# A change to a kernel

A Trainium2 kernel in raw Bass. Each change is traced through the code before it is run; then its result is given, and at the end why.

## The kernel

This version passes the check below. Parts that the changes do not touch are left out, as marked.

~~~python
import itertools
import numpy as np
import concourse.bass as bass
from concourse import mybir
from contextlib import ExitStack
F32 = mybir.dt.float32
F32R = mybir.dt.float32r
I32 = mybir.dt.int32
ALU = mybir.AluOpType
ACT = mybir.ActivationFunctionType
AX = mybir.AxisListType
B, T, C, H, D = 4, 512, 288, 16, 18
QT = T // 128
NI = 16
NE = 4
NCH = 9
V1 = D + 1
SCALE = float(D) ** -0.5
EPS = 1e-6
R2 = 98
CW_ = 256 + 3 * 32
BIG = float(2.0 ** 100)
NLT, NHT = 256 + C, 256 + C + 128
NSC = 3 * NHT
PE_NS = {"fc1": 1650, "fc2": 400, "proj": 930, "v": 930, "v2": 930, "qk": 1650, "turnx": 500, "turno": 500,
         "s1": 230, "s2": 450, "av": 230, "no": 500, "rows": 350, "s1b": 1100, "s2b": 1100, "av2": 3600, "rt": 3100}
MID_NS = (3500, 800, 800)
S1_NS = (5000, 400, 2400)
QK_LAND = 12000
BG = 3
TURN_AT = 2
LEAD = 6
W_MID = 4
DEFER = 1
LAG = 2
RING_0 = (0, 1, 2, 3, 4, 5)
RING_A = (0, 1, 7)
RING_B = (0, 1, 4, 5)
RING_B2 = (4, 0, 5, 1)
QK_TILES = [(0, 7, 0, 0, 7 * D), (0, 7, 1, C + 2 * D, 7 * D), (7, 14, 0, 7 * D, 7 * D),
            (7, 14, 1, C + 9 * D, 7 * D), (14, 16, None, 14 * D, 4 * D)]
QK_COLS = [(0, 0, C), (C + 14 * D, C, 2 * D), (C, C + 2 * D, 14 * D)]
PIECES = [(0, e, s) for i in range(4) for e in range(NE) for s in range(3)]
PIECES += [(L, 0, s) for L in range(1, 4) for s in range(3)]
def r(ap):
    return ap.bitcast(F32R)
def view(ap, part, free, dims):
    step = ap.ap[0][0]
    return bass.AP(ap.tensor, ap.offset + part * step + free,
                   [[s * step if isp else s, n] for s, n, isp in dims])
class Waits:
    def __init__(self, e):
        self.e, self.most = e, {}
    def wait_ge(self, sem, count):
        if count > self.most.get(id(sem), 0):
            self.most[id(sem)] = count
            self.e.wait_ge(sem, count)
def plan(full, s_av, s_tn, s_hh, s_fc2, s_vw, s_qw):
    steps = []
    pe = [0]
    def put(*a):
        steps.append(a)
        pe[0] += PE_NS.get(a[0], 0)
# ... lines 64 to 66 left out
    def later(what, step, *a):
        rest[what] = (step, a)
    def next_hf():
        f = hf_n[0] % 2
        hf_n[0] += 1
        settle(("HF", f))
        return f
    def settle(what):
        if what in rest:
            step, a = rest.pop(what)
            step(*a)
    def bank(k):
        settle(k)
        fills[k] += 1
        if in_pair[k]:
            other[k, fills[k] - 1] = (k - 1, in_pair[k])
        return (k, fills[k] - 1)
    def pair(k):
        settle(k)
        settle(k + 1)
        fills[k] += 1
        if fills[k + 1]:
            other[k, fills[k] - 1] = (k + 1, fills[k + 1])
        in_pair[k + 1] = fills[k]
        return (k, fills[k] - 1)
    ring_of, ring_n = [RING_0], [0]
    def ring():
        ring_n[0] += 1
        return bank(ring_of[0][ring_n[0] % len(ring_of[0])])
    jobs = [("ada", 0, 0), ("q", 0), ("v", 0), ("ada", 0, 1), ("ada", 0, 2), ("wg",), ("p", 0)]
    jobs += [("f", k) for k in range(3)]
    k_ = 3
    for i_ in range(NI + 1):
        L_, b_ = i_ // 4, i_ % 4
        if L_ < 3 and b_ == 1:
            jobs += [("ada", L_ + 1, j) for j in range(3)]
        if L_ < 3 and b_ == 2:
            jobs += [("q", L_ + 1), ("v", L_ + 1)]
        if 1 <= i_ <= 4 or (i_ and b_ == 0):
            n_ = min(3 * NE if i_ <= 4 else 3, 4 * NE * 3 + 9 - k_)
            jobs += [("f", k) for k in range(k_, k_ + n_)]
            k_ += n_
        if L_ < 3 and b_ == 3:
            jobs += [("p", L_ + 1)]
    landed, left, n_split = {}, {}, [0]
    st_fill = [0, 0]
    n_st = [0]
    n_loads = {"ada": 3, "q": 9, "v": 3, "p": 3, "wg": 2, "f": 7}
    def ahead():
        k = len(landed)
        if k >= len(jobs) or k >= n_st[0] + 2:
            return
        st_fill[k % 2] += 16 * n_loads[jobs[k][0]]
        landed[k] = st_fill[k % 2]
        put("st", jobs[k], k, left.get(k - 2))
    def stage(key):
        k = n_st[0]
        assert jobs[k] == key, (jobs[k], key)
        if k not in landed:
            ahead()
        n_st[0] += 1
        return k
    w_ready, w_free = {}, {}
    def split(key, dst):
        k = stage(key)
        m = n_split[0]
        n_split[0] += 1
        put("split", key, k, landed[k], m, w_free.get(dst))
        yield
        put("fix", key, k, m)
        left[k] = ("split", m + 1)
        w_ready[key] = m + 1
        yield
        ahead()
        yield
    n_f, f_at, b2_free = [0], [0], {}
    def prep_f():
        n_ = n_f[0]
        k, x = n_ // 3, n_ % 3
        if k >= len(PIECES):
            return
        n_f[0] += 1
        if n_ % NCH == 0:
            put("b2in", k, n_ // NCH)
        if x == 0:
            f_at[0] = stage(("f", k))
        at, m = f_at[0], n_split[0]
        n_split[0] += 1
        put("split", ("f", n_), at, landed[at], m, w_free.get(("F", n_ % NCH)))
        yield
        put("fix", ("f", n_), at, m)
        w_ready["f", n_] = m + 1
        yield
        if x == 2:
            left[at] = ("split", m + 1)
            ahead()
            yield
        if n_ % NCH == 0:
            put("b2", n_ // NCH, b2_free.get(n_ // NCH % 2))
            yield
    gr_ready, mf_ready = {}, {}
    def ada(L):
        for j in range(3):
            k = stage(("ada", L, j))
            for u in range(2):
                bk = ring()
                put("ada", L, j, u, k, landed[k], bk)
                if 2 * j + u in (2, 5):
                    gr_ready[L, (2 * j + u) // 3] = bk
                else:
                    mf_ready[L, (2 * j + u) // 3] = bk
                yield
            left[k] = ("full", bk)
            ahead()
            yield
# ... lines 182 to 185 left out
    def norm(i):
        m = n_norm[0]
        n_norm[0] += 1
        for q in range(QT):
            put("bn", i, q, last_res[i % 4])
            yield
        for it in range(3):
            put("rs", it, m)
            yield
        put("xn", i, m)
        norm_of[i] = m
        yield
    def turn_x(m, slot, L, v, b):
        for c in range(3):
            bk = ring()
            f = next_hf()
            put("turnx", c, slot, m, bk, L, v, b, f, mf_ready[L, v // 2], a_free[slot], hf_free[f])
            n_turn[0] += 1
            hf_free[f] = (s_tn, n_turn[0])
            later(bk[0], put, "turnx_lo", c, slot, bk, v, f, a_free[slot])
            a_ready[slot] = ("tn", n_turn[0])
            yield
            settle(bk[0])
    n_o = [0]
    def turn_o(slot):
        for c in range(3):
            bk = ring()
            put("turno", c, slot, n_ot[0], bk, n_o[0], a_free[slot])
            n_o[0] += 1
            later(bk[0], put, "turno_lo", c, slot, bk, n_o[0])
            a_ready[slot] = ("free", bk)
            yield
            settle(bk[0])
# ... lines 219 to 222 left out
    def qk_in(i, p0, p1, grp):
        qk_n[grp] += 12 * 16
        qk_at[i, grp] = pe[0]
        put("qkin", i, p0, p1, grp, tuple(qw), s2_done[3 if i == 12 else p1 // 2 - 1])
    def proj_qk(i):
        for t in range(5):
# ... lines 229 to 238 left out
            settle(bk[0])
            if t == 1 and i // 4 != 2:
                while s2_at[0] < (i - 1, 3 if i == 12 else 0):
                    yield
                qk_in(i, 0, 2, 0)
            if t == 3 and i // 4 != 2:
                while s2_at[0] < (i - 1, 3 if i == 12 else 1):
                    yield
# ... lines 247 to 257 left out
    def proj_v(i):
        for q in range(QT):
            bk = bank(2 + q)
            put("v", i, q, bk, a_ready[i % 2], w_ready["v", i // 4], v_done[0])
            v_ready[q] = bk
        a_free[i % 2] = bk
        w_free["q"] = w_free["v"] = bk
    m_n, m2_wait, mrow = [0] * 4, [None], {}
    hurry, stream = [False], []
    def s1_step():
        while stream and next(stream[0], "end") == "end":
            stream.pop(0)
    def s1_stream():
        while stream:
            s1_step()
            yield
    def s1_steps(i):
        def rows(g, last):
            bk = ring()
            put("rows", i, g, bk, last, m2_wait[0])
            m_n[g] += 4 * 16
            m2_wait[0] = (g, m_n[g])
            mrow[g] = m_n[g]
            s1_at[0] = (i, g)
# ... lines 282 to 307 left out
    def at_steps(i):
        exps = {}
        def s2(st):
            g, kt = st // 4, st % 4
            exps[st] = []
            for x in range(2):
                bk = pair(2 + 2 * x)
                put("s2", i, st, x, bk, mrow[g], pb_free[st % 3])
                exps[st].append(bk)
            s1_step()
            if kt == 3:
                s2_done[g] = bk
                s2_at[0] = (i, g)
        def av(st):
            g, kt = st // 4, st % 4
            if kt == 0:
# ... lines 324 to 333 left out
        def norm_o(g):
            bk = ring()
            put("no", i, g, acc[g], bk)
            os_free[0] = bk
            return bk
        acc = {}
        for st in range(17):
# ... lines 341 to 359 left out
    def stack_in2(i, landed_out):
        for blk in range(2):
            while s2_at[0] < (i - 1, 2 * blk + 1 if i % 4 else 3):
                yield
            put("stk2", i, blk, landed_out, s2_done[2 * blk + 1 if i % 4 else 3])
            qk_n[blk] += 6 * 16 + (32 if i % 4 == 0 else 0)
        qkd_free[i % 2] = tuple(qk_n)
# ... lines 367 to 392 left out
        def av2(rr, exps):
            bk = ring()
            put("av2", i, rr, bk, exps, vr[0], pb_free[2] if rr == 0 else None)
            pb_free[rr % 2] = (full[bk[0]], bk[1] + 1)
            if rr % 2:
                sw[rr // 2] += 16
                put("scr", i, rr // 2, bk)
            return bk
# ... lines 401 to 428 left out
    def gates(i, g):
        bk = bank(6 + g)
        put("gates", i, g, bk, gr_ready[i // 4, g], gb_free[g])
        gb_ready[g] = bk
    def residual(i, q, bk, g, e_=None):
        put("res", i, q, bk, g, gb_ready[g], n_res[0], e_)
        n_res[0] += 1
        last_res[i % 4] = n_res[0]
        gb_free[g] = bk
    def project(i, q):
        bk = ring()
        a = (i + 1) % 2
        put("proj", i, q, bk, a_ready[a], w_ready["p", i // 4])
        a_free[a] = bk
        w_free["p"] = bk
        return bk
# ... lines 445 to 460 left out
    def step_bg(n):
        while n > 0 and bg:
            if next(bg[0], "end") == "end":
                bg.pop(0)
            else:
                n -= 1
    def background():
        while True:
            step_bg(1)
            yield
    back = background()
    n_fc, n_f1, n_f2 = [0], [0], [0]
    def ffn_steps(i):
        L = i // 4
# ... lines 475 to 536 left out
    def drain(gen):
        for _ in gen:
            pass
    def weave(main, sides):
        last = [pe[0]] * len(sides)
        for _ in main:
            for n, (side, gap) in enumerate(sides):
                if pe[0] - last[n] >= gap:
                    next(side, None)
                    last[n] = pe[0]
    def pre(i):
        yield from turn_x(norm_of[i], i % 2, i // 4, 0, i % 4)
        yield from proj_qk(i)
    def mid(i):
        L, b = i // 4, i % 4
# ... lines 552 to 558 left out
        for _ in range(W_MID):
# ... lines 560 to 567 left out
    for _ in range(3):
# ... lines 569 to 584 left out
    for i in range(NI + 1):
        L, b = i // 4, i % 4
        if i < NI:
            nxt = pre(i + 1) if i + 1 < NI else iter(())
            if i == 0:
                nxt = itertools.chain(norm(1), nxt)
            if i + 1 < NI and (i + 1) // 4 != 2:
                stream.append(s1_steps(i + 1))
            ring_of[0] = RING_0 if L == 2 else RING_A
# ... lines 594 to 596 left out
            for n, turned in enumerate(at if L == 2 else at_steps(i)):
                if L == 2 or n >= TURN_AT and not turned:
                    next(nxt, None)
                step_bg(1)
# ... lines 601 to 615 left out
        ring_of[0] = RING_0 if i == 0 else RING_B2 if (i + 1) // 4 == 2 else RING_B
        if b == 1 and L < 3:
            bg.append(ada(L + 1))
        if b == 2 and L < 3:
            bg += [split(("q", L + 1), "q"), split(("v", L + 1), "v")]
        kind = 0 if i - 1 < 4 else 2 if (i + 1) // 4 == 2 else 1
# ... lines 622 to 627 left out
        step_bg(1000)
        if b == 3 and L < 3:
            bg.append(split(("p", L + 1), "p"))
        if i > 12:
            put("out", (i - 1) % 4, n_res[0])
    return steps, other
def build(nc, x_in, cond, layers, gate_w, out):
    ctx = ExitStack()
    with ctx:
        def sb(name, shape):
            return ctx.enter_context(nc.sbuf_tensor(name, shape, F32))
        def sem(name):
            return ctx.enter_context(nc.semaphore(name))
        X = sb("X", [128, B * QT, C])
        A = [sb(f"A{n}", [128, 5, T]) for n in range(2)]
        WQ = sb("WQ", [128, 3, 2 * C])
        WQL = sb("WQL", [128, 2, 2 * C])
        WV = sb("WV", [128, 3, C])
        WVL = sb("WVL", [128, 2, C])
        WP = sb("WP", [128, 3, C])
        WPL = sb("WPL", [128, 2, C])
        FH = sb("FH", [128, NCH * NHT])
        FL = sb("FL", [128, NCH * NLT])
        ST = [sb(f"ST{n}", [128, NSC]) for n in range(2)]
        B2 = [sb(f"B2{n}", [2, C]) for n in range(2)]
        B2S = sb("B2S", [2, C])
        HF = [sb(f"HF{n}", [128, T]) for n in range(2)]
        HH = [sb(f"HH{n}", [128, 2, T]) for n in range(3)]
        QS = sb("QS", [128, 8, T])
        KS = sb("KS", [128, 8, T])
        VT = sb("VT", [128, QT, H * V1 + 13])
        PB = [sb(f"PB{n}", [128, 4, T]) for n in range(3)]
        OT = sb("OT", [128, QT, CW_])
        XN = sb("XN", [128, QT, CW_])
        TM = [sb(f"TM{n}", [128, C]) for n in range(2)]
        GB = sb("GB", [128, 2, C])
        GR = sb("GR", [36, 2, C])
        MF = [sb(f"MF{n}", [128, 4, 3, 4]) for n in range(2)]
        ID = sb("ID", [128, 128])
        ON = sb("ON", [2, 128])
        CT = sb("CT", [128, 3, 4])
        SL = sb("SL", [128, 3, 4])
        BN = sb("BN", [128, QT, 6])
        MV = sb("MV", [128, QT, 2])
        RS = sb("RS", [128, QT])
        NB = sb("NB", [128, QT])
        VV = sb("VV", [128, 2, QT])
        OS = sb("OS", [128, T])
        MX = [sb(f"MX{n}", [128, 16]) for n in range(2)]
        M2 = sb("M2", [128, 2, 128])
        RD = [sb(f"RD{n}", [128, 16]) for n in range(2)]
        WG = sb("WG", [128, 3, 4])
        WGL = sb("WGL", [128, 2, 4])
        GL = sb("GL", [128, QT, 4])
        GK = sb("GK", [128, QT, 4])
        GC = sb("GC", [128, QT, 4])
        GE = sb("GE", [128, QT, 4])
        CW = [sb(f"CW{n}", [128, QT, 4]) for n in range(2)]
        GM = sb("GM", [128, QT])
        GS = sb("GS", [128, QT])
        PSA = ctx.enter_context(nc.psum_tensor("PSA", [128, 8 * 512], F32))
        PS = [PSA[:, n * 512:(n + 1) * 512] for n in range(8)]
        qkd = nc.dram_tensor("qkd", [2, 2, 2 * C, T], F32, kind="Internal").ap()
        vtd = nc.dram_tensor("vtd", [T, C], F32, kind="Internal").ap()
        msk = nc.dram_tensor("msk", [2, 8, 256], F32, kind="Internal").ap()
        scr = nc.dram_tensor("scr", [B, H * T * D], F32, kind="Internal").ap()
        full = [sem(f"bank{k}_full") for k in range(8)]
        free = [sem(f"bank{k}_read") for k in range(8)]
        s_init = sem("pool_constants_set")
        s_ramp = sem("pool_chain")
        s_x = [sem(f"x{b}_landed") for b in range(B)]
        s_c = sem("cond_landed")
        s_sl = sem("silu_written")
        s_st = [sem(f"stage{n}_landed") for n in range(2)]
        s_whi = sem("weights_high_written")
        s_wlo = sem("weights_low_written")
        s_wfix = sem("weights_tail_written")
        s_b2i = sem("b2_landed")
        s_b2 = sem("b2_split")
        s_stat = sem("norm_stats_written")
        s_xn = sem("norm_rows_written")
        s_tn = sem("turned_chunk_written")
        s_ahi = sem("turned_output_high_written")
        s_qh = sem("qk_high_written")
        s_qw = [sem(f"qk_out{n}_landed") for n in range(3)]
        s_qk = [sem(f"qk_in{n}_landed") for n in range(3)]
        s_m = [sem(f"max_rows{g}_landed") for g in range(4)]
        s_m2 = sem("max_rows_split")
        s_av = sem("av_step_done")
        s_ot = sem("attention_rows_written")
        s_res = sem("residual_added")
        s_hh = sem("hidden_split")
        s_fc2 = sem("fc2_tile_done")
        s_own = sem("dve_chain")
        s_msk = sem("mask_stored")
        s_vt1 = sem("vt_set_to_one")
        s_vw = [sem(f"v_rows{n}_landed") for n in range(2)]
        s_vr = sem("v_stack_landed")
        s_sw = [sem(f"scr{n}_landed") for n in range(2)]
        s_otr = sem("attention_rows_landed")
        s_gl = sem("gate_logits_ready")
        s_ge = sem("gate_exp_written")
        s_cw = sem("gate_weights_written")
        s_out = sem("out_landed")
        steps, other = plan(full, s_av, s_tn, s_hh, s_fc2, s_vw, s_qw)
        pbf = [PB[n][:, :, :].rearrange("p a n -> p (a n)") for n in range(3)]
        VF = VT[:, :, :].rearrange("p a n -> p (a n)")
        x_v = x_in.rearrange("b (q p) c -> b p q c", p=128)
        o_v = out.rearrange("b (q p) c -> b p q c", p=128)
        def flat(ap):
            return ap[:, :, :].rearrange("p a n -> p (a n)")
        def w_loads(w, bias, c0, ncol, o0, o1, o2):
            def two(s):
                return view(s[:, :], 0, o0, [(1, 128, True), (o1 - o0, 2, False), (1, ncol, False)])
            return [
                (two, w[0:256, c0:c0 + ncol].rearrange("(a p) n -> p a n", a=2)),
                (lambda s: s[0:96, o2:o2 + ncol],
                 w[256:288, c0:c0 + ncol].unsqueeze(0).to_broadcast([3, 32, ncol])),
                (lambda s: s[96:98, o2:o2 + ncol],
                 bias[:, c0:c0 + ncol].to_broadcast([2, ncol])),
            ]
        def loads_of(key):
            kind = key[0]
            if kind == "wg":
                return [
                    (lambda s: s[:, 0:8].rearrange("p (a n) -> p a n", a=2),
                     gate_w[0:256, :].rearrange("(a p) n -> p a n", a=2)),
                    (lambda s: s[0:96, 8:12], gate_w[256:288, :].unsqueeze(0).to_broadcast([3, 32, 4])),
                ]
            if kind == "f":
                L, e_, s_ = PIECES[key[1]]
                w = layers[L]
                w1, b1, c0 = w["w1"][e_], w["b1"][e_], s_ * 384
                def part(p0, p1, f0, n):
                    return lambda t: view(t[:, :], p0, f0, [(1, p1 - p0, True), (NHT, 3, False), (1, n, False)])
                tail = [(part(32 * c, 32 * c + 32, NLT, 128), w1[256:288, c0:c0 + 384].rearrange("p (j n) -> p j n", j=3))
                        for c in range(3)]
                return tail + [
                    (part(0, 128, 0, 128), w1[0:128, c0:c0 + 384].rearrange("p (j n) -> p j n", j=3)),
                    (part(0, 128, 128, 128), w1[128:256, c0:c0 + 384].rearrange("p (j n) -> p j n", j=3)),
                    (part(96, 98, NLT, 128), b1[:, c0:c0 + 384].rearrange("p (j n) -> p j n", j=3).to_broadcast([2, 3, 128])),
                    (part(0, 128, 256, C), w["w2"][e_][c0:c0 + 384, :].rearrange("(j p) n -> p j n", j=3)),
                ]
            w = layers[key[1]]
            if kind == "q":
                loads = []
                for src, dst, ncol in QK_COLS:
                    loads += w_loads(w["wqkv"], w["bqkv"], src, ncol, dst, 2 * C + dst, 4 * C + dst)
                return loads
            if kind == "v":
                return w_loads(w["wqkv"], w["bqkv"], 2 * C, C, 0, C, 2 * C)
            if kind == "p":
                return w_loads(w["wo"], w["bo"], 0, C, 0, C, 2 * C)
            c0 = key[2] * 2 * C
            return [
                (lambda s: s[:, 0:4 * C].rearrange("p (a n) -> p a n", a=2),
                 w["wada"][0:256, c0:c0 + 2 * C].rearrange("(a p) n -> p a n", a=2)),
                (lambda s: s[0:32, 4 * C:6 * C], w["wada"][256:288, c0:c0 + 2 * C]),
                (lambda s: s[32:33, 4 * C:6 * C], w["bada"][:, c0:c0 + 2 * C]),
            ]
        def split_of(key):
            if key[0] == "q":
                return flat(WQ), flat(WQL), 0, 6 * C, 4 * C, (4 * C, 2 * C)
            if key[0] == "v":
                return flat(WV), flat(WVL), 0, 3 * C, 2 * C, (2 * C, C)
            if key[0] == "p":
                return flat(WP), flat(WPL), 0, 3 * C, 2 * C, (2 * C, C)
            if key[0] == "wg":
                return flat(WG), flat(WGL), 0, 12, 8, (8, 4)
            j = key[1] % NCH
            return (FH[:, j * NHT:(j + 1) * NHT], FL[:, j * NLT:(j + 1) * NLT], key[1] % 3 * NHT, NHT, NLT,
                    (NLT, 128))
        def terms(a, wh, wl, wlast, rows=R2):
            return [(a[:, 0, :], wh[0]), (a[:, 1, :], wh[1]), (a[:, 2, :], wh[0]), (a[:, 3, :], wh[1]),
                    (a[:, 0, :], wl[0]), (a[:, 1, :], wl[1]), (a[0:rows, 4, :], wlast[0:rows])]
        def cols(t_, blk, rows, j):
            return view(t_[:, :, :], 64 * blk, j, [(1, rows, True), (32, 128, False)])
        def sp_program(e):
            w = Waits(e)
            w.wait_ge(s_init, 1)
            for c in range(3):
                n = 128 if c < 2 else 32
                e.dma_start(CT[0:n, c, :], cond[:, c * 128:c * 128 + n].rearrange("b k -> k b"),
                            allow_slow_non_contiguous=True).then_inc(s_c, 16)
            last_out = 0
            for kind, *a in steps:
                if kind == "x":
                    b, = a
                    e.dma_start(X[:, b * QT:(b + 1) * QT, :], x_v[b]).then_inc(s_x[b], 16)
                elif kind == "msk":
                    w.wait_ge(s_init, 15)
                    for n in range(2):
                        e.dma_start(msk[n], TM[n][0:8, 0:256]).then_inc(s_msk, 16)
                elif kind == "qk_lo":
                    i, t, (bk, n), u, x, old = a
                    w.wait_ge(free[bk], n + 1)
                    if old is not None:
                        for g in range(3):
                            w.wait_ge(s_qk[g], old[g])
                    h0, h1, kind_, f0, M = QK_TILES[t]
                    parts = [(kind_ * C + h0 * D, 0, M)] if t < 4 else [(14 * D, 0, 2 * D), (C + 14 * D, 2 * D, 2 * D)]
                    for f0, row0, nrow in parts:
                        e.dma_start(qkd[i % 2, :, f0:f0 + nrow, :].rearrange("c f n -> f c n"),
                                    HH[u][row0:row0 + nrow, :, :]).then_inc(s_qw[u], 16)
                elif kind == "qkin":
                    i, p0, p1, grp, outs, need = a
                    w.wait_ge(s_qw[0], outs[0])
                    w.wait_ge(s_qw[1], outs[1])
                    w.wait_ge(s_qw[2], outs[2])
                    w.wait_ge(s_init, 10)
                    if need is not None:
                        w.wait_ge(full[need[0]], need[1] + 1)
                    if i >= 12:
                        w.wait_ge(s_c, 80)
                    for kind_, dst, hls in ((0, QS, (0, 1, 0)), (1, KS, (0, 0, 1))):
                        for par in range(2):
                            for blk, hl in enumerate(hls):
                                f0 = kind_ * C + (2 * p0 + par) * D
                                src = bass.AP(qkd.tensor, qkd.offset + ((i % 2) * 2 + hl) * 2 * C * T + f0 * T,
                                              [[T, D], [2 * D * T, p1 - p0], [1, T]])
                                r0 = 64 * par + blk * D
                                e.dma_start(dst[r0:r0 + D, p0:p1, :], src).then_inc(s_qk[grp], 16)
                elif kind == "rows":
                    i, g, (bk, n), _, _ = a
                    w.wait_ge(free[bk], n + 1)
                    for par in range(2):
                        for c in range(2):
# ... lines 855 to 857 left out
                elif kind == "stk2":
                    i, blk, outs, need = a
                    w.wait_ge(full[need[0]], need[1] + 1)
                    if i % 4 == 0:
                        w.wait_ge(s_msk, 32)
                        for c, dst in ((0, QS), (1, KS)):
                            e.dma_start(dst[64 * blk + 54:64 * blk + 62, :, :].rearrange("p a (z n) -> p (a z) n", n=256),
                                        bass.AP(msk.tensor, msk.offset + c * 2048, [[256, 8], [0, 16], [1, 256]])
                                        ).then_inc(s_qk[blk], 16)
                    w.wait_ge(s_qw[0], outs[0])
                    w.wait_ge(s_qw[1], outs[1])
                    w.wait_ge(s_qw[2], outs[2])
                    for kind_, dst, hls in ((0, QS, (0, 1, 0)), (1, KS, (0, 0, 1))):
                        for n, hl in enumerate(hls):
                            src = bass.AP(qkd.tensor, qkd.offset + ((i % 2) * 2 + hl) * 2 * C * T + kind_ * C * T + 256 * blk,
                                          [[T, D], [D * T, H], [1, 256]])
                            r0 = 64 * blk + n * D
                            e.dma_start(dst[r0:r0 + D, :, :].rearrange("p a (z n) -> p (a z) n", n=256), src
                                        ).then_inc(s_qk[blk], 16)
                elif kind == "v2":
# ... lines 878 to 915 left out
                    w.wait_ge(s_sw[1], outs[1])
                    w.wait_ge(s_ahi, turned)
                    e.dma_start(OT[:, :, 0:C], scr[i % 4, :].rearrange("(q p c) -> p q c", p=128, c=C)
                                ).then_inc(s_otr, 16)
                elif kind == "out":
                    b, need = a
                    w.wait_ge(s_res, need)
                    e.dma_start(o_v[b], X[:, b * QT:(b + 1) * QT, :]).then_inc(s_out, 16)
                    last_out += 16
            w.wait_ge(s_out, last_out)
        def pool_program(e):
            w = Waits(e)
            e.memset(CT[:, :, :], 0.0).then_inc(s_init, 1)
            e.memset(SL[:, :, :], 1.0).then_inc(s_init, 1)
            for n in range(2):
                e.memset(ST[n][:, :], 0.0).then_inc(s_init, 1)
            e.memset(ID[:, :], 0.0).then_inc(s_init, 1)
            w.wait_ge(s_init, 5)
            e.affine_select(out=ID[:, :], in_=ID[:, :], compare_op=ALU.not_equal, fill=1.0, base=0,
                            pattern=[[-1, 128]], channel_multiplier=1).then_inc(s_init, 1)
            e.memset(ON[:, :], 1.0).then_inc(s_init, 1)
            for n in range(2):
                e.memset(A[n][:, 4, :], 1.0).then_inc(s_init, 1)
            e.memset(KS[:, :, :], 1.0).then_inc(s_init, 1)
            e.memset(VT[:, :, :], 1.0).then_inc(s_init, 1)
            for n, (v0, v1) in enumerate(((0.0, 1.0), (-BIG, 0.0))):
                e.memset(TM[n][0:8, 0:256], v0).then_inc(s_init, 1)
                w.wait_ge(s_init, 12 + 2 * n)
                e.affine_select(
                    out=TM[n][0:8, 0:256].rearrange("p (s j) -> p s j", s=8),
                    in_=TM[n][0:8, 0:256].rearrange("p (s j) -> p s j", s=8), compare_op=ALU.not_equal,
                    fill=v1, base=0, pattern=[[-1, 8], [0, 32]], channel_multiplier=1).then_inc(s_init, 1)
            for kind, *a in steps:
                if kind == "st":
                    key, k, left = a
                    if left is None:
                        w.wait_ge(s_init, 4)
                    elif left[0] == "full":
                        w.wait_ge(full[left[1][0]], left[1][1] + 1)
                    else:
                        w.wait_ge(s_wlo, left[1])
                        w.wait_ge(s_wfix, left[1])
                    for dst, src in loads_of(key):
                        e.dma_start(dst(ST[k % 2]), src).then_inc(s_st[k % 2], 16)
                elif kind == "b2in":
                    k, kk = a
                    w.wait_ge(s_b2, kk)
                    L, e_, _ = PIECES[k]
                    e.dma_start(B2S[:, :], layers[L]["b2"][e_].to_broadcast([2, C])).then_inc(s_b2i, 16)
                elif kind == "split":
                    key, k, _, m, _ = a
                    hi, lo, s0, nh, nl, _ = split_of(key)
                    w.wait_ge(s_whi, m + 1)
                    e.tensor_tensor(r(lo), ST[k % 2][:, s0:s0 + nl], hi[:, 0:nl], ALU.subtract).then_inc(s_wlo, 1)
                elif kind == "res":
                    i, q, (bk, n), _, _, m, _ = a
                    b = i % 4
                    w.wait_ge(free[bk], n + 1)
                    e.tensor_tensor(X[:, b * QT + q, :], X[:, b * QT + q, :], TM[m % 2][:, :],
                                    ALU.add).then_inc(s_res, 1)
                elif kind in ("dup", "otr"):
                    if kind == "dup":
                        i, (bk, n) = a
                        w.wait_ge(free[bk], n + 1)
                    else:
                        w.wait_ge(s_otr, 16 * a[2])
                    e.tensor_copy(OT[:, :, C:CW_].rearrange("p q (a n) -> p q a n", a=2),
                                  view(OT[:, :, :], 0, 256, [(1, 128, True), (CW_, QT, False), (0, 2, False), (1, 32, False)])
                                  ).then_inc(s_ot, 1)
                elif kind == "vt1":
                    done, = a
                    w.wait_ge(full[done[0]], done[1] + 1)
                    e.memset(VT[:, :, :], 1.0).then_inc(s_vt1, 1)
        def act_program(e):
            w = Waits(e)
            w.wait_ge(s_init, 2)
            w.wait_ge(s_c, 48)
            e.activation(SL[:, 0:2, :], CT[:, 0:2, :], ACT.Silu).then_inc(s_sl, 1)
            e.activation(SL[0:32, 2, :], CT[0:32, 2, :], ACT.Silu).then_inc(s_sl, 1)
            for kind, *a in steps:
                if kind == "xn":
                    i, m = a
                    b = i % 4
                    w.wait_ge(s_stat, m + 1)
                    for q in range(QT):
                        e.activation(XN[:, q, 0:256], X[:, b * QT + q, 0:256], ACT.Identity,
                                     bias=NB[:, q:q + 1], scale=RS[:, q:q + 1])
                        e.activation(XN[:, q, 256:CW_].rearrange("p (a n) -> p a n", a=3),
                                     view(X[:, :, :], 0, (b * QT + q) * C + 256, [(1, 128, True), (0, 3, False), (1, 32, False)]),
                                     ACT.Identity, bias=NB[:, q:q + 1], scale=RS[:, q:q + 1]).then_inc(s_xn, 1)
                elif kind == "turnx":
                    c, slot, m, (bk, n), L, v, b, f, mf, old_a, old = a
                    np_ = 128 if c < 2 else 96
                    w.wait_ge(free[mf[0]], mf[1] + 1)
                    if old is not None:
                        w.wait_ge(*old)
                    w.wait_ge(full[bk], n + 1)
                    if v == 2:
                        if old_a is not None:
                            w.wait_ge(full[old_a[0]], old_a[1] + 1)
                        w.wait_ge(s_init, 9)
                        e.activation(r(A[slot][0:np_, [0, 1, 4][c], :]), PS[bk][0:np_, :], ACT.Identity,
                                     scale=MF[L % 2][0:np_, v + 1, c, b:b + 1],
# ... lines 1019 to 1022 left out
                elif kind == "turno":
                    c, slot, _, (bk, n), x, old = a
                    np_ = 128 if c < 2 else 96
                    if old is not None:
                        w.wait_ge(full[old[0]], old[1] + 1)
                    w.wait_ge(full[bk], n + 1)
                    e.copy(r(A[slot][0:np_, [0, 1, 4][c], :]), PS[bk][0:np_, :]).then_inc(s_ahi, 1)
                elif kind == "qk":
                    i, t, (bk, n), u, x, old, _, _, _ = a
                    M = QK_TILES[t][4]
                    if old is not None:
                        w.wait_ge(*old)
                    w.wait_ge(full[bk], n + 1)
                    e.copy(r(HH[u][0:M, 0, :]), PS[bk][0:M, :]).then_inc(s_qh, 1)
                elif kind == "v":
                    i, q, (bk, n), _, _, old = a
                    if old is not None:
                        w.wait_ge(full[old[0]], old[1] + 1)
                    if i == 0:
                        w.wait_ge(s_init, 11)
                    if i >= 12:
                        w.wait_ge(s_vt1, 2)
# ... lines 1045 to 1047 left out
                elif kind == "s2":
                    i, st, p, (bk, n), _, old = a
                    if old is not None and old[0] == "sw":
                        w.wait_ge(s_sw[0], old[1][0])
                        w.wait_ge(s_sw[1], old[1][1])
                    elif old is not None:
                        w.wait_ge(*old)
                    w.wait_ge(full[bk], n + 1)
                    e.activation(pbf[st % 3][:, p * 1024:(p + 1) * 1024], PSA[:, bk * 512:(bk + 2) * 512], ACT.Exp,
                                 scale=SCALE).then_inc(free[bk], 1)
                elif kind == "os":
                    i, g, (bk, n), old = a
                    if old is not None:
                        w.wait_ge(full[old[0]], old[1] + 1)
                    w.wait_ge(full[bk], n + 1)
                    e.copy(OS[:, :], PS[bk][:, :]).then_inc(free[bk], 1)
                elif kind == "v2":
                    i, q, (bk, n), f, old, _, _, _ = a
                    if old is not None:
                        w.wait_ge(*old)
                    w.wait_ge(full[bk], n + 1)
                    e.copy(HF[f][:, 0:C], PS[bk][:, 0:C]).then_inc(free[bk], 1)
                elif kind == "s2b":
                    i, rr, s_, (bk, n), _, old = a
                    if old is not None:
                        w.wait_ge(*old)
                    w.wait_ge(full[bk], n + 1)
                    e.activation(PB[rr % 2][:, s_, :], PS[bk][:, :], ACT.Exp, scale=SCALE).then_inc(free[bk], 1)
                elif kind == "gates":
                    i, g, (bk, n), _, old = a
                    if old is not None:
                        w.wait_ge(free[old[0]], old[1] + 1)
                    w.wait_ge(full[bk], n + 1)
                    e.copy(GB[:, g, :], PS[bk][:, 0:C]).then_inc(free[bk], 1)
                elif kind == "rte":
                    i, m = a
                    w.wait_ge(s_gl, m + 1)
                    e.activation(GE[:, :, :], GL[:, :, :], ACT.Exp).then_inc(s_ge, 1)
                elif kind == "fc1":
                    i, _, (bk, n), _, _, f, u, old, old_hi = a
                    gelu = ACT.Gelu if i // 4 == 2 else ACT.Gelu_apprx_tanh
                    if old is not None:
                        w.wait_ge(*old)
                    if old_hi is not None:
                        w.wait_ge(*old_hi)
                    w.wait_ge(full[bk], n + 1)
                    e.activation(HF[f][:, :], PS[bk][:, :], gelu)
                    e.activation(r(HH[u][:, 0, :]), PS[bk][:, :], gelu).then_inc(free[bk], 1)
        def dve_program(e):
            w = Waits(e)
            own = 0
            hid = 0
            for kind, *a in steps:
                if kind == "split":
                    key, k, land, m, old = a
                    hi, lo, s0, nh, nl, _ = split_of(key)
                    w.wait_ge(s_st[k % 2], land)
                    if old is not None and key[0] == "f":
                        w.wait_ge(*old)
                    elif old is not None:
                        w.wait_ge(full[old[0]], old[1] + 1)
                    e.tensor_copy(r(hi), ST[k % 2][:, s0:s0 + nh]).then_inc(s_whi, 1)
                elif kind == "fix":
                    key, k, m = a
                    hi, _, s0, _, _, (f0, nf) = split_of(key)
                    w.wait_ge(s_whi, m + 1)
                    e.tensor_tensor(r(hi[64:R2 - 1, f0:f0 + nf]), ST[k % 2][64:R2 - 1, s0 + f0:s0 + f0 + nf],
                                    hi[64:R2 - 1, f0:f0 + nf], ALU.subtract).then_inc(s_wfix, 1)
                elif kind == "b2":
                    kk, old = a
                    u = kk % 2
                    w.wait_ge(s_b2i, 16 * (kk + 1))
                    if old is not None:
                        w.wait_ge(*old)
                    e.tensor_copy(r(B2[u][:, :]), B2S[:, :]).then_inc(s_own, 1)
                    own += 1
                    w.wait_ge(s_own, own)
                    e.tensor_tensor(r(B2[u][:, :]), B2S[:, :], B2[u][:, :], ALU.subtract).then_inc(s_own, 1)
                    own += 1
                    w.wait_ge(s_own, own)
                    e.tensor_copy(r(B2[u][0:1, :]), B2S[0:1, :]).then_inc(s_b2, 1)
                elif kind == "ada":
                    L, j, u, k, _, (bk, n) = a
                    v = 2 * j + u
                    w.wait_ge(full[bk], n + 1)
                    if v in (2, 5):
                        e.tensor_copy(GR[32 * (L % 2):32 * (L % 2) + 4, v // 3, :], PS[bk][0:4, 0:C]
                                      ).then_inc(free[bk], 1)
                    else:
                        vi = {0: 0, 1: 1, 3: 2, 4: 3}[v]
# ... lines 1138 to 1180 left out
                elif kind == "turnx_lo":
                    c, slot, (bk, n), v, f, old = a
                    np_ = 128 if c < 2 else 96
                    w.wait_ge(s_init, 9)
                    if old is not None:
                        w.wait_ge(full[old[0]], old[1] + 1)
                    w.wait_ge(free[bk], n + 1)
# ... lines 1188 to 1206 left out
                elif kind == "qk_lo":
                    i, t, (bk, n), u, x, _ = a
                    M = QK_TILES[t][4]
# ... lines 1210 to 1217 left out
                elif kind == "rows":
                    i, g, (bk, n), _, old = a
                    if old is not None:
                        w.wait_ge(s_m[old[0]], old[1])
                    w.wait_ge(full[bk], n + 1)
# ... lines 1223 to 1227 left out
                elif kind == "no":
# ... lines 1229 to 1235 left out
                    e.tensor_tensor(
                        OT[:, :, 72 * g:72 * g + 72].rearrange("p q (h d) -> p q h d", d=D), v[:, :, :, 0:D],
                        view(RD[x][:, :], 0, 0, [(1, 128, True), (4, 4, False), (1, 4, False), (0, D, False)]),
                        ALU.mult).then_inc(free[bk], 1)
                elif kind == "s1b":
# ... lines 1241 to 1257 left out
                elif kind == "av2":
                    i, rr, (bk, n), _, _, old = a
                    v = PS[bk][:, 0:16 * V1].rearrange("p (c d) -> p c d", d=V1)
                    if old is not None and old[0] == "sw":
                        w.wait_ge(s_sw[0], old[1][0])
                        w.wait_ge(s_sw[1], old[1][1])
# ... lines 1264 to 1296 left out
                elif kind == "rtk":
                    i, j = a
                    for lo, hi, op in ((j + 1, 4, ALU.is_ge), (0, j, ALU.is_gt)):
# ... lines 1300 to 1302 left out
                        w.wait_ge(s_own, own)
                        e.tensor_tensor(GC[:, :, lo:hi], src, GL[:, :, lo:hi], op).then_inc(s_own, 1)
                        own += 1
                        w.wait_ge(s_own, own)
# ... lines 1307 to 1343 left out
        def pe_program(e):
            w = Waits(e)
            def may_fill(bk, n):
                if n:
                    w.wait_ge(free[bk], n)
                if (bk, n) in other:
                    w.wait_ge(free[other[bk, n][0]], other[bk, n][1])
            def a_wait(ready):
                if ready[0] == "tn":
                    w.wait_ge(s_tn, ready[1])
                else:
                    w.wait_ge(free[ready[1][0]], ready[1][1] + 1)
            def token_rows(a, wh, wl, wlast, q, bk):
                tt = terms(a, wh, wl, wlast)
                for n, (x_, w_) in enumerate(tt):
                    m = e.matmul(PS[bk][:, 0:C], r(x_[:, q * 128:(q + 1) * 128]), r(w_),
                                 start=(n == 0), stop=(n == 6))
                return m
            for kind, *a in steps:
                if kind == "ada":
# ... lines 1364 to 1366 left out
                    w.wait_ge(s_sl, 2)
                    w.wait_ge(s_st[k % 2], land)
                    may_fill(bk, n)
                    if v in (2, 5):
# ... lines 1371 to 1383 left out
                elif kind == "turnx":
                    c, slot, m, (bk, n), L, v, b, _, mf, _, _ = a
                    w.wait_ge(s_init, 6)
                    may_fill(bk, n)
                    for q in range(QT):
# ... lines 1389 to 1404 left out
                elif kind == "qk":
# ... lines 1406 to 1409 left out
                    a_wait(ready)
                    w.wait_ge(s_wlo, wm)
                    w.wait_ge(s_wfix, wm)
                    may_fill(bk, n)
                    for z, (x_, w_) in enumerate(tt):
                        m = e.matmul(PS[bk][0:M, :], r(w_), r(x_), start=(z == 0), stop=(z == 6))
                    m.then_inc(full[bk], 1)
                elif kind in ("v", "v2"):
# ... lines 1418 to 1421 left out
                    a_wait(ready)
                    w.wait_ge(s_wlo, wm)
                    w.wait_ge(s_wfix, wm)
                    may_fill(bk, n)
                    token_rows(A[i % 2], [WV[:, 0, :], WV[:, 1, :]], [WVL[:, 0, :], WVL[:, 1, :]],
                               WV[:, 2, :], q, bk).then_inc(full[bk], 1)
                elif kind == "s1":
                    i, p, q, x, (bk, n), land = a
                    w.wait_ge(s_qk[min(p // 2, 2)], land)
                    may_fill(bk, n)
                    e.matmul(PS[bk][:, :], r(QS[64 * x:64 * x + 54, p, q * 128:(q + 1) * 128]),
                             r(KS[64 * x:64 * x + 54, p, :]), start=True, stop=True).then_inc(full[bk], 1)
                elif kind == "rows":
                    i, g, (bk, n), last, _ = a
# ... lines 1436 to 1438 left out
                elif kind == "s2":
                    i, st, p, (bk, n), land, _ = a
                    g, kt = st // 4, st % 4
                    w.wait_ge(s_m[g], land)
                    may_fill(bk, n)
                    for x in range(2):
# ... lines 1445 to 1465 left out
                elif kind == "s1b":
                    i, blk, j0, (bk, n), land = a
                    w.wait_ge(s_qk[blk], land)
                    may_fill(bk, n)
                    for c in range(4):
# ... lines 1471 to 1473 left out
                elif kind == "s2b":
                    i, rr, s_, (bk, n), land, _ = a
                    blk = rr // 2
                    j0 = (rr % 2) * 16 + s_ * 4
                    w.wait_ge(s_m[blk], land)
                    may_fill(bk, n)
                    for c in range(4):
# ... lines 1481 to 1483 left out
                elif kind == "av2":
                    i, rr, (bk, n), exps, land, _ = a
                    w.wait_ge(s_vr, land)
                    may_fill(bk, n)
                    for c in range(16):
# ... lines 1489 to 1493 left out
                elif kind == "gates":
                    i, g, (bk, n), gr, _ = a
                    L, b = i // 4, i % 4
                    w.wait_ge(s_init, 6)
                    w.wait_ge(free[gr[0]], gr[1] + 1)
                    may_fill(bk, n)
                    e.matmul(PS[bk][:, 0:C],
                             view(ID[:, :], 32 * (L % 2), 32 * (L % 2) + b, [(1, 4, True), (0, 128, False)]),
                             GR[32 * (L % 2):32 * (L % 2) + 4, g, :], start=True, stop=True).then_inc(full[bk], 1)
                elif kind == "proj":
                    i, q, (bk, n), ready, wm = a
                    a_wait(ready)
                    w.wait_ge(s_wlo, wm)
                    w.wait_ge(s_wfix, wm)
                    may_fill(bk, n)
                    token_rows(A[(i + 1) % 2], [WP[:, 0, :], WP[:, 1, :]], [WPL[:, 0, :], WPL[:, 1, :]],
                               WP[:, 2, :], q, bk).then_inc(full[bk], 1)
                elif kind == "rt":
                    i, (bk, n), ready, wm = a
                    tt = terms(A[(i + 1) % 2], [WG[:, 0, :], WG[:, 1, :]], [WGL[:, 0, :], WGL[:, 1, :]], WG[:, 2, :], rows=96)
                    a_wait(ready)
                    w.wait_ge(s_wlo, wm)
                    w.wait_ge(s_wfix, wm)
                    may_fill(bk, n)
                    for q in range(QT):
# ... lines 1519 to 1522 left out
                elif kind == "fc1":
# ... lines 1524 to 1527 left out
                    for s_, (_, half, j, _) in enumerate(two):
# ... lines 1529 to 1531 left out
                        for z, (x_, w_) in enumerate(terms(A[(i + 1) % 2], wh, wl, wlast)):
                            if z == 4:
                                w.wait_ge(s_wlo, wm[s_])
                                w.wait_ge(s_wfix, wm[s_])
                            m = e.matmul(PS[bk][:, s_ * 256:(s_ + 1) * 256], r(w_),
                                         r(x_[:, half * 256:(half + 1) * 256]), start=(z == 0), stop=(z == 6))
                    m.then_inc(full[bk], 1)
                elif kind == "fc2":
# ... lines 1540 to 1544 left out
                    if j == 0:
                        w.wait_ge(s_init, 7)
                        w.wait_ge(s_b2, n_ // NCH + 1)
                        may_fill(bk, n)
                        e.matmul(PS[bk][:, 0:C], r(ON[:, :]), r(B2[(n_ // NCH) % 2][:, :]), start=True, stop=False)
# ... lines 1550 to 1562 left out
_NAMES = [
# ... lines 1564 to 1568 left out
def kernel(**inputs):
# ... lines 1570 to 1573 left out
    def arg(name):
        a = np.ascontiguousarray(inputs[name])
        arrays["in_" + name] = a
        return nc.dram_tensor("in_" + name, a.shape, mybir.dt.from_np(a.dtype), kind="ExternalInput").ap()
    def row(ap):
        return ap.rearrange("(a n) -> a n", a=1)
    x, cond = arg("x"), arg("cond_1152")
    layers = []
# ... lines 1582 to 1593 left out
    out = nc.dram_tensor("out_0", (B, T, C), F32, kind="ExternalOutput").ap()
# ... lines 1595 to 1598 left out
~~~

## The check

Each version is built for the chip and then run in the instruction-level simulator with its race detector on. The run must end, and the outputs must be finite and agree with the reference within bounds. A version can fail by a data race, a semaphore race, a deadlock, NaN or inf, wrong values, a read of memory that it has not written, or a refusal by the build. The simulator fills memory that was never written with NaN and refuses most reads of bytes that still belong to an earlier tile. The race detector takes semaphore waits and drains, with what follows from them, as order. Queue order serves between TensorE's matmuls and transposes, except in the row-tile case below; on another engine it does not order a compute instruction's write after an earlier compute instruction's read, whatever the distance. It also counts as data races, when nothing orders them, two engines on one PSUM bank and 32-partition quadrant, reads included; two matmuls from different row tiles of one tiling mode into one bank and quadrant; and two Pool instructions in which different Q7 cores both read or both write the same 16 partitions, the cores being counted from each operand's start partition. A wait on an engine's compute instruction covers its earlier compute instructions. Most reads of SBUF or PSUM bytes last written under another tensor's name are refused, padding included.

## Change 1, to the kernel above

~~~diff
--- before.py
+++ after.py
@@ -109,15 +109,16 @@
         if L_ < 3 and b_ == 3:
             jobs += [("p", L_ + 1)]
     landed, left, n_split = {}, {}, [0]
-    st_fill = [0, 0]
+    st_fill = {(own, n): 0 for own in (False, True) for n in range(2)}
     n_st = [0]
     n_loads = {"ada": 3, "q": 9, "v": 3, "p": 3, "wg": 2, "f": 7}
     def ahead():
         k = len(landed)
         if k >= len(jobs) or k >= n_st[0] + 2:
             return
-        st_fill[k % 2] += 16 * n_loads[jobs[k][0]]
-        landed[k] = st_fill[k % 2]
+        which = (jobs[k][0] == "f", k % 2)
+        st_fill[which] += 16 * n_loads[jobs[k][0]]
+        landed[k] = st_fill[which]
         put("st", jobs[k], k, left.get(k - 2))
     def stage(key):
         k = n_st[0]
@@ -699,6 +700,7 @@
         s_c = sem("cond_landed")
         s_sl = sem("silu_written")
         s_st = [sem(f"stage{n}_landed") for n in range(2)]
+        s_stf = [sem(f"ffn_stage{n}_landed") for n in range(2)]
         s_whi = sem("weights_high_written")
         s_wlo = sem("weights_low_written")
         s_wfix = sem("weights_tail_written")
@@ -818,6 +820,22 @@
                     w.wait_ge(s_init, 15)
                     for n in range(2):
                         e.dma_start(msk[n], TM[n][0:8, 0:256]).then_inc(s_msk, 16)
+                elif kind == "st" and a[0][0] == "f":
+                    key, k, left = a
+                    if left is None:
+                        w.wait_ge(s_init, 4)
+                    elif left[0] == "full":
+                        w.wait_ge(full[left[1][0]], left[1][1] + 1)
+                    else:
+                        w.wait_ge(s_wlo, left[1])
+                        w.wait_ge(s_wfix, left[1])
+                    for dst, src in loads_of(key):
+                        e.dma_start(dst(ST[k % 2]), src).then_inc(s_stf[k % 2], 16)
+                elif kind == "b2in":
+                    k, kk = a
+                    w.wait_ge(s_b2, kk)
+                    L, e_, _ = PIECES[k]
+                    e.dma_start(B2S[:, :], layers[L]["b2"][e_].to_broadcast([2, C])).then_inc(s_b2i, 16)
                 elif kind == "qk_lo":
                     i, t, (bk, n), u, x, old = a
                     w.wait_ge(free[bk], n + 1)
@@ -946,7 +964,7 @@
                     in_=TM[n][0:8, 0:256].rearrange("p (s j) -> p s j", s=8), compare_op=ALU.not_equal,
                     fill=v1, base=0, pattern=[[-1, 8], [0, 32]], channel_multiplier=1).then_inc(s_init, 1)
             for kind, *a in steps:
-                if kind == "st":
+                if kind == "st" and a[0][0] != "f":
                     key, k, left = a
                     if left is None:
                         w.wait_ge(s_init, 4)
@@ -957,11 +975,6 @@
                         w.wait_ge(s_wfix, left[1])
                     for dst, src in loads_of(key):
                         e.dma_start(dst(ST[k % 2]), src).then_inc(s_st[k % 2], 16)
-                elif kind == "b2in":
-                    k, kk = a
-                    w.wait_ge(s_b2, kk)
-                    L, e_, _ = PIECES[k]
-                    e.dma_start(B2S[:, :], layers[L]["b2"][e_].to_broadcast([2, C])).then_inc(s_b2i, 16)
                 elif kind == "split":
                     key, k, _, m, _ = a
                     hi, lo, s0, nh, nl, _ = split_of(key)
@@ -1101,7 +1114,7 @@
                 if kind == "split":
                     key, k, land, m, old = a
                     hi, lo, s0, nh, nl, _ = split_of(key)
-                    w.wait_ge(s_st[k % 2], land)
+                    w.wait_ge(s_stf[k % 2] if key[0] == "f" else s_st[k % 2], land)
                     if old is not None and key[0] == "f":
                         w.wait_ge(*old)
                     elif old is not None:
~~~

### Trace

1. The diff, in order.
 - `plan`: `st_fill` becomes a dict keyed by (is-f, parity); `ahead` uses `which`. Touches the counts in `landed`.
 - `build`: two new semaphores `s_stf`.
 - `sp_program`: new branches for "st" with an "f" key (7 DMAs into `ST[k % 2]`, incrementing `s_stf`) and "b2in" (DMA into `B2S`, incrementing `s_b2i`).
 - `pool_program`: "st" limited to non-"f" keys; "b2in" removed.
 - `dve_program`: "split" waits on `s_stf` for "f" keys, else `s_st`.

2. Counts. Jobs 0..6 are ada, q, v, ada, ada, wg, p. Parity 0 holds jobs 0, 2, 4, 6: ada 48, v 96, ada 144, p 192 on `s_st[0]`. Parity 1 holds q 144, ada 192, wg 224 on `s_st[1]`. Jobs 7, 8, 9 are f: job 7 gives `s_stf[1]` 112, job 8 gives `s_stf[0]` 112, job 9 gives `s_stf[1]` 224. Each f load list has 3 tail parts plus 4 entries, which is 7, so 7 × 16 = 112 matches the increments. A later job, such as ada of layer 1, resumes from the last `s_st` value on its parity, and the f loads no longer add there. The totals agree with the issuers.

3. Are all waiters switched? The DVE "split" step receives `("f", n_)` from `prep_f` with `landed[at]` of an f job, so `key[0] == "f"` selects `s_stf`. The keys "q", "v", "p" and "wg" select `s_st`. The PE "ada" step waits `w.wait_ge(s_st[k % 2], land)` with an ada count, which is the non-f stream. Pool "split" waits only on `s_whi`. `s_b2i` keeps its waiter `16 * (kk + 1)`. Every printed waiter matches its stream.

4. Can an f load overwrite `ST` while readers remain? For job 7, `left[5]` is `("split", m+1)` of wg. SP waits `s_wlo` and `s_wfix` at m+1. `s_wlo` m+1 is the Pool subtract, which itself waited `s_whi` m+1, the DVE copy; `s_wfix` is the DVE tail subtract. All three readers of the stage are covered. For a middle f job, say 9 over 7, `left[7]` is set at x == 2 with the last of three m values; a wait on that Pool instruction covers the two earlier pieces, and likewise on DVE. Where the previous occupant is ada, the branch waits on `full` of the last ada bank, and PE's earlier matmuls are covered. The read side holds.

5. What about bytes that the previous occupant did not touch? wg writes only columns 0..11, while job 7 writes up to column 2015. The Pool memset of `ST`, the job 1 q load and the job 3 ada load wrote those. The wg load on Pool was issued after `full` of job 3's matmuls, which waited for its landing; wg's landing released DVE, then Pool's subtract, then SP. The memset precedes that Pool instruction, and waiting on it covers earlier ones. So write-after-write is ordered through the chain, although the issuer changed queue.

6. The reverse handover: a Pool load (ada, q, v or p) into a slot last filled by SP. Its wait is on `s_wlo`/`s_wfix` of the last f piece; those instructions ran after DVE waited for the complete `s_stf` count. Pool subtract reads of f data follow `s_whi`, which follows `s_stf`. Ordered both ways. The Trainium skill warns that two DMAs on one queue are not ordered, and nothing here relies on queue order.

7. Could `s_stf` be met by different increments? Two f jobs in one parity share a semaphore. The skill says that loads in flight together on one semaphore may fill each other's count. The later job is issued only after the earlier one's splits, which waited for its full 112. At the wait for 112, only those 7 DMAs exist; at 224, the next 7. Closed by `w.wait_ge(s_wlo, left[1])`.

8. `B2S`. For kk = 0 the wait for 0 is skipped; no earlier access exists. For kk = 1 SP waits `s_b2` ≥ 1, the third DVE read; the two earlier DVE reads of `B2S` precede it on the same engine. The old landing was awaited by DVE through `s_b2i`. For the last kk the same lines repeat. `b2in` for kk is put before `b2` kk and after `b2` kk − 1, since `prep_f` finishes each piece before the next as a generator. No overlap arises.

9. Does moving blocking waits onto SP close a cycle? SP now stalls on Pool's `s_wlo`, and Pool's "otr" stalls on SP's `s_otr`. Every engine walks the same `steps` list. "st" is appended by `ahead` after the "split" and "fix" named in `left` were appended; "b2in" waits for an earlier "b2". Thus SP at these two steps needs only Pool, DVE and PE work placed earlier. Pool's earlier "otr" needs SP loads put earlier, which SP has already passed. The printed step waits of Pool (among them `free[bk]` by DVE, `s_whi` by the same step's DVE) also point to the same or earlier steps. "qkin" and "stk2" waits name `s2_done`, already recorded. Some puts (in `mid`, `at2_steps`) are left out, so their exact position is not examined. No backward edge appears.

10. Start-up: SP's `s_init` waits are 1 for cond and 15 for "msk"; Pool reaches its init increments without SP. The first f step comes after seven non-f jobs, whose Pool loads do not need the f stream.

11. Dispatch and names. On Pool an "st" with an f key falls through: no other branch tests "st". On SP, `key, k, left = a` has three values, matching `put("st", jobs[k], k, left.get(k - 2))`. `own` in the comprehension is local to `plan`; DVE's counter is untouched. `s_stf` is created before the programs use it. `last_out` is not shadowed in SP.

12. Legality on the SP queue. The skill ties transpose to HWDGE, and cast or accumulate to GpSimd. The destinations are F32 `ST` and `B2S`, and `fc` weights feed them through plain copies; the array dtypes come from `kernel`, partly left out. Since `w_loads` and f loads serve ST as plain fp32 copies and nothing names a cast, no SWDGE-only feature is visible. Destinations put partitions in dim 0; last dims are contiguous runs of 128 or 288 elements. Descriptors: even on one engine, 128 × 3 runs is 384, far below 65,535. The 7 loads write disjoint regions: w2 ends at 256 + 288 = 544 = `NLT`, the tails take partitions 0..95 and the bias 96..97 from there.

13. Weighing. No fault was met. The riskiest new access is the SP write into `ST[k % 2]` while Pool and DVE may still read the former stage; `w.wait_ge(s_wlo, left[1])` with `w.wait_ge(s_wfix, left[1])` closes it, and `s_stf` counts stay exclusive to one issuer. The remaining risk lies in a cycle through left-out SP steps. The forecast is a pass.

Verdict before the run: it passes the check (chance of passing: 88 in 100).

### Result

The version passed the check. It also gave the right result on a Trainium2 chip.

## Why change 1 passed

A near version failed with a data race:

~~~text
RaceCondition: Single-core race (core 0)
WRITE(B2S) without proper synchronization with prior op READ(B2S) which is DVE instruction #168, but this WRITE is only synchronized with DVE instructions through #162. The current op is SDMA packets on HWDGE queue of SP (qSPDynamicHW) engines 0,1 (#116 on engine 0).
Prior Instruction I-6774 : DVE TensorTensor wait:S[dve_chain]>=55 out=[dt.float32r@B20_set:[[288, 2], [1, 288]]] in=[dt.float32@B2S_set:[[288, 2], [1, 288]], dt.float32@B20_set:[[288, 2], [1, 288]]] op=AluOpType.subtract  update:S[dve_chain]++1
[cut]
~~~

From that version to this one:

~~~diff
--- before.py
+++ after.py
@@ -976,9 +976,4 @@
                     for dst, src in loads_of(key):
                         e.dma_start(dst(ST[k % 2]), src).then_inc(s_st[k % 2], 16)
-                elif kind == "b2in":
-                    k, kk = a
-                    w.wait_ge(s_b2, kk)
-                    L, e_, _ = PIECES[k]
-                    e.dma_start(B2S[:, :], layers[L]["b2"][e_].to_broadcast([2, C])).then_inc(s_b2i, 16)
                 elif kind == "split":
                     key, k, _, m, _ = a
~~~

The easiest place to break was the handover of `b2in` from Pool to SP. `B2S` is a single buffer and DVE waits only for a count, `w.wait_ge(s_b2i, 16 * (kk + 1))`. One load per `kk` adds 16, so that count holds only with a single issuer. The change deletes the Pool branch, so SP's `e.dma_start(B2S[:, :], ...)` is the only load. `w.wait_ge(s_b2, kk)` holds that load until the third DVE read of the previous block.

The near version keeps the Pool branch as well, so each `b2in` step loads `B2S` twice and adds 32. Pool's 16 can release DVE while SP's load of the same `kk` is still to come. SP waits only for the previous block's `s_b2`. The message agrees: SP's write to `B2S` is synchronised through DVE #162, but the subtract reading `B2S` is #168. The subtract writes `B20`, so `kk` is even, though its value is not printed; at `kk` = 0 Pool's 16 alone meets DVE's wait, and from `kk` = 1 on the surplus 16 of each earlier block can meet it too.

The rule comes from the code: one 16-count load per `kk`. The skill page on DMA semaphores warns likewise about DMAs in flight that share a semaphore. The `ST` loads are safe because `left` makes the next load wait for `s_wlo` and `s_wfix`, or for `full` of the last ada bank.

The trace in hindsight. Step 8 decided it: `s_b2` orders SP's next load of `B2S` after DVE's reads. It did not spell out that one issuer per `kk` is what makes 16 × (kk + 1) right; step 1 records the removal.

Step 10 is false in "SP's `s_init` waits are 1 for cond and 15 for "msk"": SP also has `w.wait_ge(s_init, 10)` in "qkin", and `w.wait_ge(s_init, 4)` in the new "st" branch. Pool's 15 initial increments need nothing from SP, so the conclusion stands.

The counts in steps 2, 5 and 12 (192, 224, 112, column 2015, 384) recount correctly.

Step 9 rested on left-out puts, and step 12 on dtypes set partly in left-out `kernel`. The pass settles both doubts, and the chip run gave the right result.

To carry over. When a DMA load moves to another issuing engine, check that the old issuer's branch is gone: with both left, a completion count sized for one load is met early, and the second write can fall on the consumer's reads.
